# A change to a kernel

A Trainium2 kernel in raw Bass. Each change is traced through the code before it is run; then its result is given, and at the end why.

## The inputs

From the reference program:

~~~python
kernel_name = 'mk_prb_d1_jaxref_r8_d2275f'
_drawn_inputs = setup_inputs
def setup_inputs(seed: int=0):
    np.random.seed(seed)
    _w = jnp.asarray
    def _L0_attn_setup():
        import jax, jax.numpy as jnp
        import numpy as np
        B, S, E, H = (2, 256, 128, 8)
        DH = E // H
        F = DH // 2
        key = jax.random.key(seed)
        ks = jax.random.split(key, 7)
        sc = E ** (-0.5)
        return {'x': jax.random.normal(ks[0], (B, S, E), dtype=jnp.float32), 'Wq': jax.random.normal(ks[1], (E, E), dtype=jnp.float32) * sc, 'Wk': jax.random.normal(ks[2], (E, E), dtype=jnp.float32) * sc, 'Wv': jax.random.normal(ks[3], (E, E), dtype=jnp.float32) * sc, 'norm_w': jnp.ones((H, DH), dtype=jnp.float32), 'Wo': jax.random.normal(ks[4], (E, E), dtype=jnp.float32) * sc, 'bo': jnp.zeros((E,), dtype=jnp.float32), 'diff_weight': jnp.float32(0.2)}
    _L0_attn_in = _L0_attn_setup()
    def _L0_ffn_setup():
        import jax, jax.numpy as jnp
        import numpy as np
        D_MODEL, FF_DIM = (128, 256)
        N_SHARED, N_ROUTED, TOP_K = (1, 8, 2)
        BATCH, SEQ = (2, 256)
        key = jax.random.key(seed)
        ks = jax.random.split(key, 8)
        init = lambda k, shape: jax.random.normal(k, shape, jnp.float32) * 0.02
        x = jax.random.normal(ks[0], (BATCH, SEQ, D_MODEL), jnp.float32)
        Wg = init(ks[1], (D_MODEL, N_ROUTED))
        Ws1 = init(ks[2], (D_MODEL, FF_DIM))
        Ws3 = init(ks[3], (D_MODEL, FF_DIM))
        Ws2 = init(ks[4], (FF_DIM, D_MODEL))
        We1 = init(ks[5], (N_ROUTED, D_MODEL, FF_DIM))
        We3 = init(ks[6], (N_ROUTED, D_MODEL, FF_DIM))
        We2 = init(ks[7], (N_ROUTED, FF_DIM, D_MODEL))
        return {'x': x, 'Wg': Wg, 'Ws1': Ws1, 'Ws3': Ws3, 'Ws2': Ws2, 'We1': We1, 'We3': We3, 'We2': We2}
    _L0_ffn_in = _L0_ffn_setup()
    _d = {'L0_attn_x': _L0_attn_in['x'], 'L0_attn_Wq': _L0_attn_in['Wq'], 'L0_attn_Wk': _L0_attn_in['Wk'], 'L0_attn_Wv': _L0_attn_in['Wv'], 'L0_attn_norm_w': _L0_attn_in['norm_w'], 'L0_attn_Wo': _L0_attn_in['Wo'], 'L0_attn_bo': _L0_attn_in['bo'], 'L0_attn_diff_weight': _L0_attn_in['diff_weight'], 'L0_ffn_Wg': _L0_ffn_in['Wg'], 'L0_ffn_Ws1': _L0_ffn_in['Ws1'], 'L0_ffn_Ws3': _L0_ffn_in['Ws3'], 'L0_ffn_Ws2': _L0_ffn_in['Ws2'], 'L0_ffn_We1': _L0_ffn_in['We1'], 'L0_ffn_We3': _L0_ffn_in['We3'], 'L0_ffn_We2': _L0_ffn_in['We2']}
    _x0 = _d['L0_attn_x']
    _d['L0_attn_x'] = jax.random.normal(jax.random.fold_in(jax.random.key(seed), 1), (8, 512, 128), dtype=_x0.dtype)
    del _x0
    return _d
def setup_inputs(seed=0):
    import zlib
    import numpy as np
    out = dict(_drawn_inputs(seed))
    spreads = {'L0_attn_norm_w': (1.0, 0.2), 'L0_attn_bo': (0.0, 0.1)}
    factors = {'L0_ffn_Wg': 8.0,
     'L0_ffn_Ws1': 8.0,
     'L0_ffn_Ws3': 8.0,
     'L0_ffn_Ws2': 8.0,
     'L0_ffn_We1': 8.0,
     'L0_ffn_We3': 8.0,
     'L0_ffn_We2': 8.0}
    for name, (base, spread) in spreads.items():
        noise = np.random.default_rng([zlib.crc32(name.encode()), seed]).standard_normal(out[name].shape)
        drawn = base * np.exp(spread * noise) if base else spread * noise
        out[name] = jnp.asarray(drawn.astype(out[name].dtype))
    for name, factor in factors.items():
        out[name] = (out[name] * factor).astype(out[name].dtype)
    return out
~~~

## The kernel

This version passes the check below. Parts that the changes do not touch are left out, as marked.

~~~python
import concourse.bass as bass
from concourse import mybir
from contextlib import ExitStack
def differential_attention_moe_block(
    nc: bass.Bass,
    x_in: bass.AP,
    Wq: bass.AP,
    Wk: bass.AP,
    Wv: bass.AP,
    norm_w: bass.AP,
    Wo: bass.AP,
    bo: bass.AP,
    diff_weight: bass.AP,
    Wg: bass.AP,
    Ws1: bass.AP,
    Ws3: bass.AP,
    Ws2: bass.AP,
    We1: bass.AP,
    We3: bass.AP,
    We2: bass.AP,
    out: bass.AP,
):
# ... lines 23 to 25 left out
    ALU = mybir.AluOpType
    ACT = mybir.ActivationFunctionType
    AX = mybir.AxisListType.X
    BATCH, SEQ, D = x_in.shape
    H, DH = norm_w.shape
    MAPS = 2
    FD = DH // MAPS
    HM = H * MAPS
    E = We1.shape[0]
    FF = We1.shape[2]
    TOPK, SHARED = 2, 1
    P = 128
    QT = SEQ // P
    PARTS = 3
    TERMS = PARTS * PARTS * FD
    ROWS = TERMS + PARTS
    SCALE = float(FD) ** -0.5
    LN_EPS = 1e-5
    RMS_EPS = 2.0 ** -23
    GROUPS = HM // 4
    TILES = HM * QT
    UNITS = HM * QT // 2
    VW = 32
    NP = 8
    NHB = 4
    FC = FF // P
    CH = (E + SHARED) * FC
    RCH = E * FC
    NRW = 4
    NWB = 2
    LAG = 3
    EARLY = HM // 2
    LN_STEPS, TOP_STEPS, MS_STEPS, OE_STEPS = 7, 19, 5, 4 * QT + 4
    q_scr = nc.dram_tensor("q_scr", (2, PARTS, P, SEQ), bf16, kind="Internal").ap()
    k_scr = nc.dram_tensor("k_scr", (2, 2 * PARTS - 1, P, SEQ), bf16, kind="Internal").ap()
    m_scr = nc.dram_tensor("m_scr", (2, PARTS, HM, SEQ), bf16, kind="Internal").ap()
    w_scr = nc.dram_tensor("w_scr", (2, E * SEQ), f32, kind="Internal").ap()
    ctx = ExitStack()
    with ctx:
        def sb(name, shape, dt=f32):
            return ctx.enter_context(nc.sbuf_tensor(name, shape, dt))
        def pb(name, shape):
            return ctx.enter_context(nc.psum_tensor(name, shape, f32))
        def sem(name):
            return ctx.enter_context(nc.semaphore(name))
        ident = sb("ident", [P, P])
        ident_b = sb("ident_b", [P, P], bf16)
        wqkvT = sb("wqkvT", [P, 3, P])
        woT = sb("woT", [P, P])
        nw_col = sb("nw_col", [P, 1])
        bo_col = sb("bo_col", [P, 1])
        dw_col = sb("dw_col", [P, 1])
        ndw = sb("ndw", [P, 1])
        omd = sb("omd", [P, 1])
        wos = sb("wos", [P, 1])
        bos = sb("bos", [P, 1])
        wg = sb("wg", [P, E])
        w13h = sb("w13h", [P, E + SHARED, 2 * FF], f32r)
        w13l = sb("w13l", [P, E + SHARED, 2 * FF], f32r)
        w2h = sb("w2h", [P, E + SHARED, FC, D], f32r)
# ... lines 86 to 97 left out
        xl = [sb(f"xl{i}", [P, SEQ], f32r) for i in range(2)]
        qparts = sb("qparts", [P, PARTS, SEQ], bf16)
        kparts = sb("kparts", [P, PARTS, SEQ], bf16)
        ones_b = sb("ones_b", [PARTS, SEQ], bf16)
        qop = [sb(f"qop{i}", [ROWS, HM, SEQ], bf16) for i in range(2)]
        kop = [sb(f"kop{i}", [ROWS, HM, SEQ], bf16) for i in range(2)]
        vop = [sb(f"vop{i}", [P, QT, H, VW]) for i in range(2)]
        rowmax = sb("rowmax", [P, HM, QT])
        mpad = sb("mpad", [P, QT, P], bf16)
        mparts = mpad[:, :, 0:PARTS * HM].rearrange("p t (a m) -> p t a m", a=PARTS)
        mres = sb("mres", [P, QT, 2, HM])
        mrows = sb("mrows", [PARTS * HM, SEQ], bf16)
        probs = sb("probs", [P, NP, SEQ])
        oT = sb("oT", [P, GROUPS, SEQ])
        o_inv = sb("o_inv", [P, HM])
        o_sc = sb("o_sc", [P, HM, DH])
        o_n = sb("o_n", [P, QT, D])
        o_st = sb("o_st", [P, 2, QT])
# ... lines 116 to 123 left out
        sil = sb("sil", [P, 2, SEQ])
        w13 = sil
        hid = probs[:, 0:NHB, :]
        qres = probs[:, NP - 2, :]
        kres = probs[:, NP - 1, :]
        hh = sb("hh", [P, 2, SEQ], f32r)
        hl = sb("hl", [P, 2, SEQ], f32r)
        w2n = (E + SHARED) * FC * D
        w2 = probs[:, 0:-(-w2n // SEQ), :].rearrange("p a s -> p (a s)")[:, 0:w2n]\
            .rearrange("p (e c d) -> p e c d", c=FC, d=D)
        yT = nT
        res = sb("res", [P, QT, D])
        w_raw = res
        S = [pb(f"S{i}", [P, 2, SEQ]) for i in range(2)]
        ST = [pb(f"ST{i}", [P, SEQ]) for i in range(3)]
        O = pb("O", [P, SEQ])
        s_wraw, s_small, s_wbig = sem("w_raw_loaded"), sem("small_loaded"), sem("w_big_loaded")
        s_id, s_wT, s_wTc, s_const = sem("ident_set"), sem("wT_ready"), sem("wT_copied"), sem("const_steps")
        s_half, s_pad, s_v0, s_w13, s_kone = sem("half_set"), sem("pad_set"), sem("v_set"), sem("w13_split"), sem("k_ones_set")
        s_w13l = [sem(f"w13_loaded{n}") for n in range(NWB)]
        s_woT, s_w2s = sem("woT_ready"), sem("w2_scaled")
        s_xin, s_ln, s_xT, s_xTc, s_xs = sem("x_loaded"), sem("ln_steps"), sem("xT_ready"), sem("xT_copied"), sem("x_split")
        s_q, s_k, s_v, s_g = sem("q_ready"), sem("k_ready"), sem("v_ready"), sem("g_ready")
        s_q1, s_k1, s_vc, s_z = sem("q1_ready"), sem("k1_ready"), sem("v_copied"), sem("z_copied")
        s_qr, s_kr, s_q3, s_k3 = sem("q_res"), sem("k_res"), sem("q_split"), sem("k_split")
        s_qst, s_kst, s_ql, s_kl = sem("q_stored"), sem("k_stored"), [sem("q_loaded0"), sem("q_loaded1")], [sem("k_loaded0"), sem("k_loaded1")]
        s_eg, s_tk, s_rwT, s_rwc = sem("gate_exp"), sem("top_steps"), sem("rwT_ready"), sem("rwT_copied")
        s_rws, s_rwb = sem("rw_stored"), [sem(f"rw_loaded{n}") for n in range(NRW)]
        s_s, s_mx, s_ms, s_mT, s_mc = sem("s_ready"), sem("max_ready"), sem("max_split"), sem("mT_ready"), sem("m_copied")
        s_mst, s_ml = sem("m_stored"), sem("m_loaded")
        s_st, s_p, s_av, s_oe = sem("st_ready"), sem("probs_ready"), sem("av_done"), sem("o_copied")
        s_ot, s_on, s_nT, s_nc = sem("oT_ready"), sem("o_steps"), sem("nT_ready"), sem("nT_copied")
        s_h1, s_h3, s_si, s_hm, s_hw = sem("h1_ready"), sem("h3_ready"), sem("silu_ready"), sem("hid_ready"), sem("hidw_ready")
        s_y, s_wo, s_yc, s_u = sem("down_done"), sem("y_ready"), sem("y_copied"), sem("u_ready")
        s_rs, s_rp = sem("ln_pow"), sem("rms_pow")
        s_rank, s_warm, s_ones = sem("rank_set"), sem("table_warm"), sem("ones_set")
        s_hh, s_hl = sem("hh_ready"), sem("hl_ready")
        s_xr, s_out, s_ost = sem("xres_loaded"), sem("res_ready"), sem("out_stored")
        block = ctx.enter_context(nc.Block())
        def batches(eng, attend, ffn):
            attend(0, 0, more=True, behind=False)
            with eng.Fori(0, BATCH // 2 - 1) as i:
                for par in range(2):
                    ffn(2 * i + par, par, more=True, prep=True)
                    attend(2 * i + par + 1, 1 - par, more=True, behind=True)
            ffn(BATCH - 2, 0, more=True, prep=False)
            attend(BATCH - 1, 1, more=False, behind=True)
            ffn(BATCH - 1, 1, more=False, prep=False)
        @block.sync
        def _(sp):
            sp.dma_start(xin[:, :, :], x_in[0].rearrange("(t p) d -> p t d", p=P)).then_inc(s_xin, 16)
            for j, w in enumerate((Wq, Wk, Wv, Wo)):
                sp.dma_start(w_raw[:, j, :], w).then_inc(s_wraw, 16)
            sp.dma_start(nw_col[:, :], norm_w.rearrange("h (e o) -> (h e) o", o=1)).then_inc(s_small, 16)
            sp.dma_start(bo_col[:, :], bo.rearrange("(d o) -> d o", o=1)).then_inc(s_small, 16)
            sp.dma_start(dw_col[:, :], diff_weight.partition_broadcast(P)).then_inc(s_small, 16)
            sp.dma_start(wg[:, :], Wg).then_inc(s_small, 16)
            sp.dma_start(w2[:, 0, :, :], Ws2.rearrange("(c f) d -> f c d", f=P)).then_inc(s_wbig, 16)
            for c in range(FC):
                sp.dma_start(w2[:, 1:, c, :], We2[:, c * P:(c + 1) * P, :].rearrange("e f d -> f e d"))\
                  .then_inc(s_wbig, 16)
            def load_x(x):
                sp.wait_ge(s_ln, LN_STEPS * (x - 1) + 3)
                sp.dma_start(xin[:, :, :], x_in[x].rearrange("(t p) d -> p t d", p=P)).then_inc(s_xin, 16)
            def lay_qk(x, par):
                sp.wait_ge(s_q3, 3 * x + 3)
                sp.dma_start(q_scr[par].rearrange("a p t -> p a t"), qparts[:, :, :]).then_inc(s_qst, 16)
                sp.wait_ge(s_k3, 3 * x + 3)
                sp.dma_start(k_scr[par, 0:PARTS].rearrange("a p t -> p a t"), kparts[:, :, :]).then_inc(s_kst, 16)
                sp.dma_start(k_scr[par, PARTS:].rearrange("a p t -> p a t"), kparts[:, 0:PARTS - 1, :])\
                  .then_inc(s_kst, 16)
                R = PARTS * FD
                sp.wait_ge(s_qst, 16 * x + 16)
                for r in range(PARTS):
                    sp.dma_start(qop[par][r * R:(r + 1) * R, :, :],
                                 q_scr[par].rearrange("a (f m) t -> (a f) m t", m=HM)).then_inc(s_ql[par], 16)
                sp.wait_ge(s_kst, 32 * x + 32)
                for r in range(PARTS):
                    sp.dma_start(kop[par][r * R:(r + 1) * R, :, :],
                                 k_scr[par, r:r + PARTS].rearrange("a (f m) t -> (a f) m t", m=HM))\
                      .then_inc(s_kl[par], 16)
            def lay_m(n, par, m0=0, m1=HM):
                sp.wait_ge(s_mc, n + 1)
                sp.dma_start(m_scr[par].rearrange("a m t -> (a m) t"), mrows[:, :]).then_inc(s_mst, 16)
                sp.wait_ge(s_mst, 16 * n + 16)
                sp.dma_start(qop[par][TERMS:ROWS, m0:m1, :], m_scr[par, :, m0:m1, :]).then_inc(s_ml, 16)
            def store_rw(x, par):
                sp.wait_ge(s_rwc, x + 1)
                sp.dma_start(w_scr[par].rearrange("(e t) -> e t", e=E), rwT[:, :]).then_inc(s_rws, 16)
            def load_rw(x, par):
                sp.wait_ge(s_rws, 16 * x + 16)
                sp.wait_ge(s_hw, RCH * x)
                for e in range(NRW):
                    sp.dma_start(rwb[:, e, :], w_scr[par, e * SEQ:(e + 1) * SEQ].partition_broadcast(P))\
                      .then_inc(s_rwb[e], 16)
            def load_res(b):
                sp.dma_start(res[:, :, :], x_in[b].rearrange("(t p) d -> p t d", p=P)).then_inc(s_xr, 16)
            load_x(1)
            sp.wait_ge(s_ones, 1)
            for i in range(2):
                sp.dma_start(kop[i][TERMS:ROWS, :, :], ones_b[:, :].unsqueeze(1).to_broadcast([PARTS, HM, SEQ]))\
                  .then_inc(s_kone, 16)
            lay_qk(0, 0)
            lay_qk(1, 1)
            store_rw(0, 0)
            load_rw(0, 0)
            lay_m(0, 0, 0, EARLY)
            lay_m(1, 0, EARLY, HM)
            sp.wait_ge(s_wT, 1)
            load_res(0)
            def store_out(b):
                sp.wait_ge(s_out, b + 1)
                sp.dma_start(out[b].rearrange("(t p) d -> p t d", p=P), res[:, :, :]).then_inc(s_ost, 16)
            def attend(b, par, more, behind):
                if behind:
                    store_out(b - 1)
                    sp.wait_ge(s_ost, 16 * b)
                    load_res(b)
            def ffn(b, par, more, prep):
                if prep:
                    load_x(b + 2)
                if more:
                    store_rw(b + 1, 1 - par)
                    lay_m(b + 2, 1 - par)
                if prep:
                    sp.wait_ge(s_st, TILES * (b + 1))
                    lay_qk(b + 2, par)
                if more:
                    load_rw(b + 1, 1 - par)
# ... lines 253 to 256 left out
        def _(gp):
# ... lines 258 to 265 left out
            def split(x, n, s_res, s_parts, parts, r):
                if n == 0:
                    gp.wait_ge(s_res, x + 1)
                    nc.gpsimd.tensor_tensor(parts[:, 1, :], r, ones, ALU.mult).then_inc(s_parts, 1)
                if n == 1:
                    gp.wait_ge(s_parts, 3 * x + 1)
                    nc.gpsimd.tensor_tensor(r, r, parts[:, 1, :], ALU.subtract).then_inc(s_parts, 1)
                if n == 2:
                    gp.wait_ge(s_parts, 3 * x + 2)
                    nc.gpsimd.tensor_tensor(parts[:, 2, :], r, ones, ALU.mult).then_inc(s_parts, 1)
            def split_q(x, n):
                split(x, n, s_qr, s_q3, qparts, qres)
            def split_k(x, n):
                split(x, n, s_kr, s_k3, kparts, kres)
            def split_x(x, par):
                gp.wait_ge(s_xTc, x + 1)
                nc.gpsimd.tensor_tensor(xh[par][:, :], xT[:, :], ones, ALU.mult).then_inc(s_xs, 1)
                gp.wait_ge(s_xs, 2 * x + 1)
                nc.gpsimd.tensor_tensor(xl[par][:, :], xT[:, :], xh[par][:, :].bitcast(f32), ALU.subtract)\
                  .then_inc(s_xs, 1)
            def load_w13(e):
                for side, (ws, we) in enumerate(((Ws1, We1), (Ws3, We3))):
                    gp.dma_start(w13[:, e % NWB, side * FF:(side + 1) * FF], we[e - SHARED] if e else ws)\
                      .then_inc(s_w13l[e % NWB], 16)
            gp.wait_ge(s_half, 2)
            ones = one[:, :].to_broadcast([P, SEQ])
            def norm_pow(x):
                gp.wait_ge(s_ln, LN_STEPS * x + 6)
                nc.gpsimd.tensor_tensor(ln_s[:, 4, :], ln_s[:, 3, :], half[:, :], ALU.pow).then_inc(s_rs, 1)
            def rms_pow(b):
                gp.wait_ge(s_on, OE_STEPS * b + 4 * QT + 3)
                nc.gpsimd.tensor_tensor(o_st[:, 0, :], o_st[:, 1, :], half[:, :], ALU.pow).then_inc(s_rp, 1)
# ... lines 298 to 332 left out
            def attend(b, par, more, behind):
                pass
            def ffn(b, par, more, prep):
                for c in range(CH):
                    if prep and c == 3:
                        norm_pow(b + 2)
                    if c == 14:
                        rms_pow(b)
                    if c >= SHARED * FC:
                        e = c // FC - SHARED
                        if c % FC == 0:
                            gp.wait_ge(s_rwb[e % NRW], 16 * (E // NRW) * b + 16 * (e // NRW + 1))
                        gp.wait_ge(s_hm, CH * b + c + 1)
                        nc.gpsimd.tensor_tensor(hid[:, c % NHB, :], hid[:, c % NHB, :], rwb[:, e % NRW, :],
                                                ALU.mult).then_inc(s_hw, 1)
                    if prep and 8 <= c < 11:
                        split_q(b + 2, c - 8)
                    if prep and 11 <= c < 14:
                        split_k(b + 2, c - 11)
                if prep:
                    gp.wait_ge(s_h3, CH * (b + 1))
                    split_x(b + 2, par)
            batches(gp, attend, ffn)
        @block.scalar
        def _(act):
            def copy_xT(x):
                act.wait_ge(s_xT, x + 1)
                if x is not 0:
                    act.wait_ge(s_xs, 2 * x)
                    act.wait_ge(s_g, x)
                nc.scalar.activation(xT[:, :], ST[1][:, :], ACT.Copy).then_inc(s_xTc, 1)
            def copy_q(x):
                act.wait_ge(s_q, x + 1)
                if x is not 0:
                    act.wait_ge(s_qst, 16 * x)
                nc.scalar.activation(qparts[:, 0, :], ST[2][:, :], ACT.Copy).then_inc(s_q1, 1)
            def copy_k(x):
                act.wait_ge(s_k, x + 1)
                if x is not 0:
                    act.wait_ge(s_kst, 32 * x)
                nc.scalar.activation(kparts[:, 0, :], ST[0][:, :], ACT.Copy).then_inc(s_k1, 1)
            def copy_v(x, par):
                act.wait_ge(s_v, x + 1)
                nc.scalar.activation(vop[par][:, :, :, 0:DH],
                                     ST[1][:, :].rearrange("p (t h e) -> p t h e", t=QT, h=H),
                                     ACT.Copy).then_inc(s_vc, 1)
            def copy_z(x, bank):
                act.wait_ge(s_g, x + 1)
                nc.scalar.activation(zg[:, :, :].rearrange("p t e -> p (t e)"), ST[bank][:, 0:QT * E], ACT.Copy)\
                   .then_inc(s_z, 1)
            def gate_exp(x):
                act.wait_ge(s_z, x + 1)
                act.wait_ge(s_tk, TOP_STEPS * x)
                nc.scalar.activation(eg[:, :, :], zg[:, :, :], ACT.Exp, scale=-1.0).then_inc(s_eg, 1)
            def copy_rwT(x, bank=0):
                act.wait_ge(s_rwT, x + 1)
                act.wait_ge(s_rws, 16 * x)
                nc.scalar.activation(rwT[:, :], ST[bank][0:E, :], ACT.Copy).then_inc(s_rwc, 1)
            def copy_m(n, bank, first=False):
                act.wait_ge(s_mT, n + 1)
                if not first:
                    act.wait_ge(s_mst, 16 * n)
                nc.scalar.activation(mrows[:, :], bank[0:PARTS * HM, 0:SEQ // 2].bitcast(bf16), ACT.Copy)\
                   .then_inc(s_mc, 1)
            act.wait_ge(s_wT, 1)
            for j in range(2):
                nc.scalar.activation(wqkvT[:, j, :].rearrange("p (f m) -> p m f", m=HM),
                                     ST[0][:, j * P:(j + 1) * P].rearrange("p (m f) -> p m f", m=HM),
                                     ACT.Copy).then_inc(s_wTc, 1)
            nc.scalar.activation(wqkvT[:, 2, :], ST[0][:, 2 * P:3 * P], ACT.Copy).then_inc(s_wTc, 1)
            copy_xT(0)
            copy_q(0)
            copy_k(0)
            act.wait_ge(s_v0, 4)
            copy_v(0, 0)
            copy_z(0, 2)
            gate_exp(0)
            copy_xT(1)
            copy_q(1)
            copy_k(1)
            copy_v(1, 1)
            copy_z(1, 2)
            copy_rwT(0, 1)
            copy_m(0, ST[0], first=True)
            def warm(func):
                nc.scalar.activation(scrap[:, :], bos[:, 0:1], func).then_inc(s_warm, 1)
            def attend(b, par, more, behind):
                if not behind:
                    act.wait_ge(s_w2s, 3)
                for s in range(TILES):
                    if behind and s < 2:
                        act.wait_ge(s_hl, CH * b - 1 + s)
                    act.wait_ge(s_st, TILES * b + s + 1)
                    if s >= NP:
                        act.wait_ge(s_av, TILES * b + s - NP + 1)
                    nc.scalar.activation(probs[:, s % NP, :], ST[s % 3][:, :], ACT.Exp, scale=SCALE).then_inc(s_p, 1)
                    if more and s == 2:
                        gate_exp(b + 1)
                    if behind and s == 1:
                        copy_y(b - 1)
                    if not behind and s == 3:
                        copy_m(1, O)
                    if s % 16 == 4 and s > 16:
                        copy_o(b, s // 16 - 1)
                warm(ACT.Silu)
                copy_o(b, GROUPS - 1)
            def copy_y(b):
                act.wait_ge(s_wo, b + 1)
                nc.scalar.activation(yT[:, :], O[:, :], ACT.Identity, bias=bos[:, 0:1]).then_inc(s_yc, 1)
            def copy_o(b, g):
                act.wait_ge(s_av, TILES * b + 16 * (g + 1))
                nc.scalar.activation(oT[:, g, :], O[:, :], ACT.Copy).then_inc(s_oe, 1)
            def round_hid(b, c):
                if c < SHARED * FC:
                    act.wait_ge(s_hm, CH * b + c + 1)
                else:
                    act.wait_ge(s_hw, RCH * b + c - SHARED * FC + 1)
                if c >= 2:
                    act.wait_ge(s_y, CH * b + c - 1)
                nc.scalar.activation(hh[:, c % 2, :], hid[:, c % NHB, :], ACT.Copy).then_inc(s_hh, 1)
            def load_rw(b, par, e):
                act.wait_ge(s_hw, RCH * b + (e - NRW + 1) * FC)
                act.dma_start(rwb[:, e % NRW, :], w_scr[par, e * SEQ:(e + 1) * SEQ].partition_broadcast(P))\
                   .then_inc(s_rwb[e % NRW], 16)
            def ffn(b, par, more, prep):
                for c in range(CH):
                    if c >= 2:
                        round_hid(b, c - 2)
                    act.wait_ge(s_h1, CH * b + c + 1)
                    if c >= 2:
                        act.wait_ge(s_hm, CH * b + c - 1)
                    nc.scalar.activation(sil[:, c % 2, :], S[c % 2][:, 0, :], ACT.Silu).then_inc(s_si, 1)
                    e = c // 2 - SHARED + 2
                    if c % 2 == 0 and NRW <= e < E:
                        load_rw(b, par, e)
                    if more and c == 0:
                        copy_rwT(b + 1)
                    if more and c == 2:
                        copy_m(b + 2, ST[1])
                    if prep:
                        if c == 5:
                            copy_xT(b + 2)
                        if c == 6:
                            copy_q(b + 2)
                        if c == 7:
                            copy_k(b + 2)
                        if c == 9:
                            copy_v(b + 2, par)
                        if c == 11:
                            copy_z(b + 2, 1)
                    if c == 15:
                        act.wait_ge(s_nT, b + 1)
                        nc.scalar.activation(nT[:, :], ST[2][:, :], ACT.Copy).then_inc(s_nc, 1)
                round_hid(b, CH - 2)
                round_hid(b, CH - 1)
                if more:
                    warm(ACT.Exp)
                else:
                    copy_y(b)
            batches(act, attend, ffn)
        @block.vector
        def _(dve):
            V = nc.vector
            def step(ins, s, n):
                ins.then_inc(s, 1)
                dve.wait_ge(s, n)
            def per_tile(col, width):
                return col.unsqueeze(2).to_broadcast([P, col.shape[1], width])
            def chained(makes, s, at, waits):
                def link(n, make):
                    def run():
                        if n:
                            dve.wait_ge(s, at + n)
                        if n in waits:
                            waits[n]()
                        make().then_inc(s, 1)
                    return run
                return [link(n, make) for n, make in enumerate(makes)]
            def norm_steps(x, first=False):
                def loaded():
                    dve.wait_ge(s_xin, 16 * x + 16)
                def free():
                    if not first:
                        dve.wait_ge(s_xT, x)
                def rooted():
                    dve.wait_ge(s_rs, x + 1)
# ... lines 519 to 527 left out
            def residue(x, s_first, s_done, s_parts, parts, r, bank):
                dve.wait_ge(s_first, x + 1)
                if x is not 0:
                    dve.wait_ge(s_parts, 3 * x)
                V.tensor_tensor(r, ST[bank][:, :], parts[:, 0, :], ALU.subtract).then_inc(s_done, 1)
            def top_steps(x):
                at = TOP_STEPS * x
                T = [tk[:, n, :, :] for n in range(9)]
                C = [tks[:, n, :] for n in range(8)]
                def st(n, make):
                    def run():
                        if n == 1:
                            dve.wait_ge(s_eg, x + 1)
                        else:
                            dve.wait_ge(s_tk, at + n - 1)
                        if n == TOP_STEPS and x is not 0:
                            dve.wait_ge(s_rwT, x)
                        make().then_inc(s_tk, 1)
                    return run
# ... lines 547 to 570 left out
            def row_max(x, u):
                dve.wait_ge(s_s, UNITS * x + u + 1)
                V.reduce_max(rowmax[:, u // 2, u % 2 * 2:u % 2 * 2 + 2], S[u % 2][:, :, :], AX).then_inc(s_mx, 1)
            def split_max(n, x, m0=0, m1=HM, first=False):
                def reduced():
                    if first:
                        dve.wait_ge(s_pad, 1)
                    else:
                        dve.wait_ge(s_mT, n)
                    dve.wait_ge(s_mx, UNITS * x + 2 * m1)
                m = rowmax[:, m0:m1, :].rearrange("p m t -> p t m")
                part = [mparts[:, :, a, m0:m1] for a in range(PARTS)]
                left = [mres[:, :, a, m0:m1] for a in range(PARTS - 1)]
                return chained([
                    lambda: V.tensor_scalar(part[0], m, -1.0, None, ALU.mult),
# ... lines 586 to 590 left out
            V.memset(ones_b[:, :], 1.0).then_inc(s_ones, 1)
            for run in norm_steps(0, first=True):
                run()
            dve.wait_ge(s_small, 64)
# ... lines 595 to 601 left out
            for run in norm1[:3]:
                run()
            residue(0, s_q1, s_qr, s_q3, qparts, qres, 2)
            residue(0, s_k1, s_kr, s_k3, kparts, kres, 0)
            for n, part in ((1, 1), (3, 2)):
                dve.wait_ge(s_kr if n == 1 else s_k3, 1 if n == 1 else 2)
                V.tensor_copy(kparts[:, part, :], kres).then_inc(s_k3, 1)
                if n == 1:
                    dve.wait_ge(s_k3, 1)
                    V.tensor_tensor(kres, kres, kparts[:, 1, :], ALU.subtract).then_inc(s_k3, 1)
            for run in norm1[3:]:
                run()
# ... lines 614 to 617 left out
            top = top_steps(0)
            early = split_max(0, 0, 0, EARLY, first=True)
            for u in range(UNITS):
                row_max(0, u)
                if u < TOP_STEPS:
                    top[u]()
                if u == 5:
                    residue(1, s_q1, s_qr, s_q3, qparts, qres, 2)
                if u == 7:
                    residue(1, s_k1, s_kr, s_k3, kparts, kres, 0)
                if 0 <= u - 2 * EARLY - 2 < MS_STEPS:
                    early[u - 2 * EARLY - 2]()
            for run in split_max(1, 0, EARLY, HM):
                run()
            def residual(b):
                dve.wait_ge(s_u, b + 1)
                dve.wait_ge(s_xr, 16 * b + 16)
                V.tensor_tensor(res[:, :, :].rearrange("p t d -> p (t d)"), O[:, :],
                                res[:, :, :].rearrange("p t d -> p (t d)"), ALU.add).then_inc(s_out, 1)
            def attend(b, par, more, behind):
                if more:
                    top = top_steps(b + 1)
                    for u in range(UNITS):
                        row_max(b + 1, u)
                        if behind and u == 1:
                            residual(b - 1)
                        if 4 <= u < 4 + TOP_STEPS:
                            top[u - 4]()
                elif behind:
                    residual(b - 1)
            def unpack_o(b, t):
                o = ST[(2, 0)[t % 2]][:, :].rearrange("p (m c) -> p m c", m=HM)
                second = o_inv[:, :].rearrange("p (h i) -> p h i", i=MAPS)[:, :, 1:2]
                both = o_sc[:, :, :].rearrange("p (h i) e -> p h i e", i=MAPS)
                return [
                    lambda: V.reciprocal(o_inv[:, :].unsqueeze(2), o[:, :, DH:DH + 1]),
                    lambda: V.tensor_scalar(second, second, ndw[:, 0:1], None, ALU.mult),
                    lambda: V.tensor_tensor(o_sc[:, :, :], o[:, :, 0:DH], per_tile(o_inv[:, :], DH), ALU.mult),
                    lambda: V.tensor_tensor(o_n[:, t, :].rearrange("p (h e) -> p h e", h=H), both[:, :, 0, :],
                                            both[:, :, 1, :], ALU.add),
                ]
            def o_steps(b):
                def transposed(t):
                    return lambda: dve.wait_ge(s_ot, QT * b + t + 1)
                def rooted():
                    dve.wait_ge(s_rp, b + 1)
# ... lines 664 to 671 left out
            SIDE = {0: [("n", 0), ("n", 1)], 1: [("n", 2), ("n", 3)],
# ... lines 673 to 677 left out
            def rest_hid(b, c):
                dve.wait_ge(s_hh, CH * b + c + 1)
                if c >= 2:
                    dve.wait_ge(s_y, CH * b + c - 1)
                V.tensor_tensor(hl[:, c % 2, :], hid[:, c % NHB, :], hh[:, c % 2, :].bitcast(f32), ALU.subtract)\
                 .then_inc(s_hl, 1)
            def ffn(b, par, more, prep):
                norm = norm_steps(b + 2) if prep else None
                o = o_steps(b)
                if more:
                    for run in split_max(b + 2, b + 1):
                        run()
                for c in range(CH):
# ... lines 691 to 701 left out
                    if prep and c == 7:
                        residue(b + 2, s_q1, s_qr, s_q3, qparts, qres, 2)
                    if prep and c == 8:
                        residue(b + 2, s_k1, s_kr, s_k3, kparts, kres, 0)
                rest_hid(b, CH - 2)
                rest_hid(b, CH - 1)
# ... lines 708 to 710 left out
        def _(pe):
            mm, tr = nc.tensor.matmul, nc.tensor.transpose
            def tiles_T(dst, src, idn, s):
                for t in range(QT):
                    last = tr(dst[:, t * P:(t + 1) * P], src(t), idn)
                last.then_inc(s, 1)
            def do_xT(x, bank):
                pe.wait_ge(s_ln, LN_STEPS * x + LN_STEPS)
                tiles_T(ST[bank][:, :], lambda t: xn[:, t, :], ident[:, :], s_xT)
            def project(x, j, bank, s):
                pe.wait_ge(s_xTc, x + 1)
                mm(ST[bank][:, :], wqkvT[:, j, :], xT[:, :], start=True, stop=True).then_inc(s, 1)
            def do_v(x, bank):
                for t in range(QT):
                    last = mm(ST[bank][:, t * P:(t + 1) * P], xT[:, t * P:(t + 1) * P], wqkvT[:, 2, :],
                              start=True, stop=True)
                last.then_inc(s_v, 1)
            def do_g(x, bank):
                for t in range(QT):
                    last = mm(ST[bank][:, t * E:(t + 1) * E], xT[:, t * P:(t + 1) * P], wg[:, :],
                              start=True, stop=True)
                last.then_inc(s_g, 1)
            def do_rwT(x, bank=0):
                pe.wait_ge(s_tk, TOP_STEPS * x + TOP_STEPS)
                tiles_T(ST[bank][0:E, :], lambda t: rw[:, t, :], ident[:, :], s_rwT)
            def do_mT(n, bank):
                pe.wait_ge(s_ms, MS_STEPS * n + MS_STEPS)
                tiles_T(bank[:, 0:SEQ // 2].bitcast(bf16), lambda t: mpad[:, t, :], ident_b[:, :], s_mT)
            def score_unit(x, par, u, half, first=False):
                if half == 0 and (u >= 2 or not first):
                    pe.wait_ge(s_mx, UNITS * x + u - 1)
                t = u % 2 * 2 + half
                ins = mm(S[u % 2][:, half, :], qop[par][0:TERMS, u // 2, t * P:(t + 1) * P],
                         kop[par][0:TERMS, u // 2, :], start=True, stop=True)
                if half == 1:
                    ins.then_inc(s_s, 1)
            pe.wait_ge(s_id, 4)
            pe.wait_ge(s_wraw, 64)
            for j in range(4):
                last = tr(ST[0][:, j * P:(j + 1) * P], w_raw[:, j, :], ident[:, :])
            last.then_inc(s_wT, 1)
            do_xT(0, 1)
            pe.wait_ge(s_wTc, 3)
            project(0, 0, 2, s_q)
            pe.wait_ge(s_woT, 1)
            project(0, 1, 0, s_k)
            do_v(0, 1)
            pe.wait_ge(s_small, 64)
            pe.wait_ge(s_qr, 1)
            do_g(0, 2)
            pe.wait_ge(s_ql[0], 48)
            pe.wait_ge(s_kl[0], 48)
            for u in range(UNITS):
                for half in range(2):
                    score_unit(0, 0, u, half, first=True)
                if u == 1:
                    pe.wait_ge(s_vc, 1)
                    do_xT(1, 1)
                if u == 3:
                    pe.wait_ge(s_z, 1)
                    project(1, 0, 2, s_q)
                if u == 5:
                    pe.wait_ge(s_kr, 1)
                    project(1, 1, 0, s_k)
                if u == 7:
                    do_v(1, 1)
                if u == 9:
                    pe.wait_ge(s_qr, 2)
                    do_g(1, 2)
                if u == TOP_STEPS + 2:
                    pe.wait_ge(s_vc, 2)
                    do_rwT(0, 1)
                if u == 2 * EARLY + MS_STEPS + 3:
                    pe.wait_ge(s_kr, 2)
                    do_mT(0, ST[0])
            def finish(b):
                pe.wait_ge(s_yc, b + 1)
                tiles_T(O[:, :], lambda t: yT[:, t * P:(t + 1) * P], ident[:, :], s_u)
            def score_tile(b, par, s, more):
                if s == 0:
                    pe.wait_ge(s_rwc, b + 1)
                if s == 0 and more:
                    pe.wait_ge(s_vc, b + 2)
                    pe.wait_ge(s_z, b + 2)
                if s >= 3:
                    pe.wait_ge(s_p, TILES * b + s - 2)
                m, t = s // (4 * QT) * 4 + s % 4, s // 4 % QT
                mm(ST[s % 3][:, :], kop[par][:, m, t * P:(t + 1) * P], qop[par][:, m, :],
                   start=True, stop=True).then_inc(s_st, 1)
                if more:
                    score_unit(b + 1, 1 - par, s // 2, s % 2)
            def start_attend(b, par, more, behind, s):
                if s == 0:
                    pe.wait_ge(s_kone, 32)
                    pe.wait_ge(s_ml, 16 * b + (32 if behind else 16))
                    if more:
                        pe.wait_ge(s_ql[1 - par], 24 * (b + par) + 48)
                        pe.wait_ge(s_kl[1 - par], 24 * (b + par) + 48)
                score_tile(b, par, s, more)
            def attend(b, par, more, behind):
                pe.wait_ge(s_vc, b + 1)
                if not behind:
                    for s in range(3):
                        start_attend(b, par, more, behind, s)
                for quad in range(GROUPS * QT + 1):
                    if quad < GROUPS * QT:
                        for s in range(4 * quad, 4 * quad + 4):
                            if not behind and s == EARLY * QT:
                                pe.wait_ge(s_ml, 32)
                            if s >= 3:
                                score_tile(b, par, s, more)
                    if quad == 0 and not behind:
                        do_mT(1, O)
                    if quad == 0 and behind:
                        finish(b - 1)
                    if quad:
                        g, t = divmod(quad - 1, QT)
                        if quad == 1 and behind:
                            pe.wait_ge(s_out, b)
                        if quad == 1 and not behind:
                            pe.wait_ge(s_mc, 2)
                        if t == 0 and g:
                            pe.wait_ge(s_oe, GROUPS * b + g)
                        for j in range(4):
                            s = 4 * (quad - 1) + j
                            pe.wait_ge(s_p, TILES * b + s + 1)
                            mm(O[VW * j:VW * (j + 1), :], vop[par][:, t, (4 * g + j) // MAPS, :],
                               probs[:, s % NP, :], start=(t == 0), stop=(t == QT - 1),
                               tile_position=(0, VW * j)).then_inc(s_av, 1)
            def do_oT(b, t, bank):
                for g in range(GROUPS):
                    last = tr(ST[bank][:, g * P:(g + 1) * P], oT[:, g, t * P:(t + 1) * P], ident[:, :])
                last.then_inc(s_ot, 1)
            def down(b, c):
                pe.wait_ge(s_hl, CH * b + c + 1)
                wh, wl = w2h[:, c // FC, c % FC, :], w2l[:, c // FC, c % FC, :]
                mm(O[:, :], wh, hh[:, c % 2, :], start=(c == 0), stop=False)
                mm(O[:, :], wh, hl[:, c % 2, :], start=False, stop=False)
                mm(O[:, :], wl, hh[:, c % 2, :], start=False, stop=False).then_inc(s_y, 1)
            def ffn(b, par, more, prep):
                pe.wait_ge(s_p, TILES * (b + 1))
# ... lines 852 to 854 left out
                for c in range(CH):
# ... lines 856 to 859 left out
                    for side, s in ((0, s_h1), (1, s_h3)):
                        at = slice(side * FF + c % FC * P, side * FF + c % FC * P + P)
                        dst = S[c % 2][:, side, :]
                        mm(dst, w13h[:, c // FC, at], xh[par][:, :], start=True, stop=False)
                        mm(dst, w13h[:, c // FC, at], xl[par][:, :], start=False, stop=False)
                        mm(dst, w13l[:, c // FC, at], xh[par][:, :], start=False, stop=True).then_inc(s, 1)
                    if c >= LAG:
                        down(b, c - LAG)
# ... lines 868 to 907 left out
                for c in range(CH - LAG, CH):
                    if more:
# ... lines 910 to 912 left out
                        if s == 2:
                            pe.wait_ge(s_nc, b + 1)
                            pe.wait_ge(s_hm, CH * (b + 1))
                        start_attend(b + 1, 1 - par, prep, True, s)
                    down(b, c)
                pe.wait_ge(s_nc, b + 1)
                mm(O[:, :], woT[:, :], nT[:, :], start=False, stop=True).then_inc(s_wo, 1)
            batches(pe, attend, ffn)
            finish(BATCH - 1)
_INS = ['L0_attn_x', 'L0_attn_Wq', 'L0_attn_Wk', 'L0_attn_Wv', 'L0_attn_norm_w', 'L0_attn_Wo', 'L0_attn_bo',
        'L0_attn_diff_weight', 'L0_ffn_Wg', 'L0_ffn_Ws1', 'L0_ffn_Ws3', 'L0_ffn_Ws2', 'L0_ffn_We1', 'L0_ffn_We3',
        'L0_ffn_We2']
def kernel(**inputs):
    import numpy as np
    import concourse.bacc as bacc
    from concourse.bass_utils import run_bass_kernel_spmd
    nc = bacc.Bacc("TRN2", target_bir_lowering=False, num_devices=1)
    arrays, args = {}, []
    for name in _INS:
# ... lines 932 to 935 left out
        args.append(nc.dram_tensor(f"in_{name}", a.shape, mybir.dt.from_np(a.dtype), kind="ExternalInput").ap())
    shape = inputs['L0_attn_x'].shape
    args.append(nc.dram_tensor("out_x", shape, mybir.dt.float32, kind="ExternalOutput").ap())
# ... lines 939 to 942 left out
~~~

## The check

Each version is built for the chip and then run in the instruction-level simulator with its race detector on. The run must end, and the outputs must be finite and agree with the reference within bounds. A version can fail by a data race, a semaphore race, a deadlock, NaN or inf, wrong values, a read of memory that it has not written, or a refusal by the build. The simulator fills memory that was never written with NaN and refuses most reads of bytes that still belong to an earlier tile.

## Change 1, to the kernel above

~~~diff
--- before.py
+++ after.py
@@ -54,10 +54,9 @@
     NRW = 4
     NWB = 2
     LAG = 3
+    QKD = 16 * PARTS * PARTS
     EARLY = HM // 2
     LN_STEPS, TOP_STEPS, MS_STEPS, OE_STEPS = 7, 19, 5, 4 * QT + 4
-    q_scr = nc.dram_tensor("q_scr", (2, PARTS, P, SEQ), bf16, kind="Internal").ap()
-    k_scr = nc.dram_tensor("k_scr", (2, 2 * PARTS - 1, P, SEQ), bf16, kind="Internal").ap()
     m_scr = nc.dram_tensor("m_scr", (2, PARTS, HM, SEQ), bf16, kind="Internal").ap()
     w_scr = nc.dram_tensor("w_scr", (2, E * SEQ), f32, kind="Internal").ap()
     ctx = ExitStack()
@@ -146,7 +145,7 @@
         s_q, s_k, s_v, s_g = sem("q_ready"), sem("k_ready"), sem("v_ready"), sem("g_ready")
         s_q1, s_k1, s_vc, s_z = sem("q1_ready"), sem("k1_ready"), sem("v_copied"), sem("z_copied")
         s_qr, s_kr, s_q3, s_k3 = sem("q_res"), sem("k_res"), sem("q_split"), sem("k_split")
-        s_qst, s_kst, s_ql, s_kl = sem("q_stored"), sem("k_stored"), [sem("q_loaded0"), sem("q_loaded1")], [sem("k_loaded0"), sem("k_loaded1")]
+        s_ql, s_kl = [sem("q_loaded0"), sem("q_loaded1")], [sem("k_loaded0"), sem("k_loaded1")]
         s_eg, s_tk, s_rwT, s_rwc = sem("gate_exp"), sem("top_steps"), sem("rwT_ready"), sem("rwT_copied")
         s_rws, s_rwb = sem("rw_stored"), [sem(f"rw_loaded{n}") for n in range(NRW)]
         s_s, s_mx, s_ms, s_mT, s_mc = sem("s_ready"), sem("max_ready"), sem("max_split"), sem("mT_ready"), sem("m_copied")
@@ -186,22 +185,18 @@
                 sp.wait_ge(s_ln, LN_STEPS * (x - 1) + 3)
                 sp.dma_start(xin[:, :, :], x_in[x].rearrange("(t p) d -> p t d", p=P)).then_inc(s_xin, 16)
             def lay_qk(x, par):
-                sp.wait_ge(s_q3, 3 * x + 3)
-                sp.dma_start(q_scr[par].rearrange("a p t -> p a t"), qparts[:, :, :]).then_inc(s_qst, 16)
-                sp.wait_ge(s_k3, 3 * x + 3)
-                sp.dma_start(k_scr[par, 0:PARTS].rearrange("a p t -> p a t"), kparts[:, :, :]).then_inc(s_kst, 16)
-                sp.dma_start(k_scr[par, PARTS:].rearrange("a p t -> p a t"), kparts[:, 0:PARTS - 1, :])\
-                  .then_inc(s_kst, 16)
-                R = PARTS * FD
-                sp.wait_ge(s_qst, 16 * x + 16)
-                for r in range(PARTS):
-                    sp.dma_start(qop[par][r * R:(r + 1) * R, :, :],
-                                 q_scr[par].rearrange("a (f m) t -> (a f) m t", m=HM)).then_inc(s_ql[par], 16)
-                sp.wait_ge(s_kst, 32 * x + 32)
-                for r in range(PARTS):
-                    sp.dma_start(kop[par][r * R:(r + 1) * R, :, :],
-                                 k_scr[par, r:r + PARTS].rearrange("a (f m) t -> (a f) m t", m=HM))\
-                      .then_inc(s_kl[par], 16)
+                for a in range(PARTS):
+                    sp.wait_ge(s_q1 if a == 0 else s_q3, x + 1 if a == 0 else 3 * x + 2 * a - 1)
+                    for r in range(PARTS):
+                        at = (a * PARTS + r) * FD
+                        sp.dma_start(qop[par][at:at + FD, :, :], qparts[:, a, :])\
+                          .then_inc(s_ql[par], 16)
+                for a in range(PARTS):
+                    sp.wait_ge(s_k1 if a == 0 else s_k3, x + 1 if a == 0 else 3 * x + 2 * a - 1)
+                    for r in range(PARTS):
+                        at = (r * PARTS + a) * FD
+                        sp.dma_start(kop[par][at:at + FD, :, :], kparts[:, a, :])\
+                          .then_inc(s_kl[par], 16)
             def lay_m(n, par, m0=0, m1=HM):
                 sp.wait_ge(s_mc, n + 1)
                 sp.dma_start(m_scr[par].rearrange("a m t -> (a m) t"), mrows[:, :]).then_inc(s_mst, 16)
@@ -355,21 +350,21 @@
             batches(gp, attend, ffn)
         @block.scalar
         def _(act):
-            def copy_xT(x):
+            def copy_xT(x, first=False):
                 act.wait_ge(s_xT, x + 1)
-                if x is not 0:
+                if not first:
                     act.wait_ge(s_xs, 2 * x)
                     act.wait_ge(s_g, x)
                 nc.scalar.activation(xT[:, :], ST[1][:, :], ACT.Copy).then_inc(s_xTc, 1)
-            def copy_q(x):
+            def copy_q(x, par, first=False):
                 act.wait_ge(s_q, x + 1)
-                if x is not 0:
-                    act.wait_ge(s_qst, 16 * x)
+                if not first:
+                    act.wait_ge(s_ql[1 - par], QKD // 2 * (x + par))
                 nc.scalar.activation(qparts[:, 0, :], ST[2][:, :], ACT.Copy).then_inc(s_q1, 1)
-            def copy_k(x):
+            def copy_k(x, par, first=False):
                 act.wait_ge(s_k, x + 1)
-                if x is not 0:
-                    act.wait_ge(s_kst, 32 * x)
+                if not first:
+                    act.wait_ge(s_kl[1 - par], QKD // 2 * (x + par))
                 nc.scalar.activation(kparts[:, 0, :], ST[0][:, :], ACT.Copy).then_inc(s_k1, 1)
             def copy_v(x, par):
                 act.wait_ge(s_v, x + 1)
@@ -400,16 +395,16 @@
                                      ST[0][:, j * P:(j + 1) * P].rearrange("p (m f) -> p m f", m=HM),
                                      ACT.Copy).then_inc(s_wTc, 1)
             nc.scalar.activation(wqkvT[:, 2, :], ST[0][:, 2 * P:3 * P], ACT.Copy).then_inc(s_wTc, 1)
-            copy_xT(0)
-            copy_q(0)
-            copy_k(0)
+            copy_xT(0, first=True)
+            copy_q(0, 0, first=True)
+            copy_k(0, 0, first=True)
             act.wait_ge(s_v0, 4)
             copy_v(0, 0)
             copy_z(0, 2)
             gate_exp(0)
             copy_xT(1)
-            copy_q(1)
-            copy_k(1)
+            copy_q(1, 1)
+            copy_k(1, 1)
             copy_v(1, 1)
             copy_z(1, 2)
             copy_rwT(0, 1)
@@ -473,9 +468,9 @@
                         if c == 5:
                             copy_xT(b + 2)
                         if c == 6:
-                            copy_q(b + 2)
+                            copy_q(b + 2, par)
                         if c == 7:
-                            copy_k(b + 2)
+                            copy_k(b + 2, par)
                         if c == 9:
                             copy_v(b + 2, par)
                         if c == 11:
@@ -758,8 +753,8 @@
             pe.wait_ge(s_small, 64)
             pe.wait_ge(s_qr, 1)
             do_g(0, 2)
-            pe.wait_ge(s_ql[0], 48)
-            pe.wait_ge(s_kl[0], 48)
+            pe.wait_ge(s_ql[0], QKD)
+            pe.wait_ge(s_kl[0], QKD)
             for u in range(UNITS):
                 for half in range(2):
                     score_unit(0, 0, u, half, first=True)
@@ -804,8 +799,8 @@
                     pe.wait_ge(s_kone, 32)
                     pe.wait_ge(s_ml, 16 * b + (32 if behind else 16))
                     if more:
-                        pe.wait_ge(s_ql[1 - par], 24 * (b + par) + 48)
-                        pe.wait_ge(s_kl[1 - par], 24 * (b + par) + 48)
+                        pe.wait_ge(s_ql[1 - par], QKD // 2 * (b + par) + QKD)
+                        pe.wait_ge(s_kl[1 - par], QKD // 2 * (b + par) + QKD)
                 score_tile(b, par, s, more)
             def attend(b, par, more, behind):
                 pe.wait_ge(s_vc, b + 1)
~~~

### Trace

1. Hunks in order.
 - Constants: `QKD = 16 * PARTS * PARTS` = 144 is new; DRAM scratch `q_scr` and `k_scr` go.
 - Semaphores: `s_qst` and `s_kst` go; `s_ql` and `s_kl` stay, one per parity.
 - `lay_qk`: two-stage store and load becomes nine direct SBUF-to-SBUF DMAs for q and nine for k, from `qparts`/`kparts` into `qop[par]`/`kop[par]`, waiting on `s_q1`/`s_q3` and `s_k1`/`s_k3`.
 - Scalar `copy_xT`, `copy_q`, `copy_k`: `x is not 0` becomes `not first`; the reuse waits move to `s_ql[1 - par]` and `s_kl[1 - par]`.
 - Scalar prologue and `ffn`: call sites gain `par` and `first`.
 - Tensor prologue and `start_attend`: thresholds 48 and 24 become 144 and 72.

2. Sizes. `norm_w` gives H = 8, and D = 128 gives DH = 16, so FD = 8, HM = 16, TERMS = 72, ROWS = 75, SEQ = 512, TILES = 64, BATCH = 8. The largest row start is (2*3+2)*8 = 64, ending at 72. Rows 72 to 74 belong to `lay_m` and the ones load and are not touched. SBUF tensors do not change, so no space sum is needed.

3. Do the terms still pair up? Before, row block r*3+a held q part a and k part (r+a) mod 3, nine pairs. Now q uses `at = (a * PARTS + r) * FD`, so block i*3+j holds q part i; k uses `at = (r * PARTS + a) * FD`, so block i*3+j holds k part j. Blocks 0 to 8 give (0,0),(0,1),(0,2),(1,0)...(2,2). All nine pairs appear once; only summation order differs. Every row 0 to 71 of each operand is written.

4. Does the reshaping keep element order? The destination is `qop[par][at:at+FD, :, :]`, shape [8, 16, 512]; the source is `qparts[:, a, :]`, [128, 512]. Source partition p = f*16+m follows the weight layout `"p (f m) -> p m f"` in `wqkvT`. Flattened, (f, m, t) on both sides agree at 65,536 elements, and each destination partition receives sixteen source partitions. Both sides take partitions from dim 0 alone, and the destination's later dims step inside the row, as the Trainium skill's DMA page demands. That page chooses the engine count k from the largest number up to 16 dividing both slowest dims, here 8 and 128, so k = 8, with the sequencer adding the other 8: each DMA still totals 16. Descriptors of 1 KiB number far below 65,535 per engine. The Trainium skill does not say whether the builder insists on equal shapes rather than equal counts; this stays as the residual doubt.

5. Are parts finished when each DMA starts? For a = 0 the wait is `s_q1 >= x + 1`, raised by the Activation write of `qparts[:, 0, :]`. For a = 1 it is 3x+1: `split` n = 0 writes part 1 and raises it. For a = 2 it is 3x+3: n = 1 raises 3x+2 for the residue, n = 2 writes part 2 and raises 3x+3. For k at x = 0 the vector loop raises 1 for part 1, 2 for the subtraction, 3 for part 2. Same numbering, so each producer is waited on by its own completion.

6. Can a part be overwritten while a DMA still reads it? `copy_q(x, par)` waits `s_ql[1 - par] >= 72 * (x + par)`.
 - x = 1, par = 1: `s_ql[0] >= 144`, the nine loads of x = 0.
 - x = 2, par = 0: `s_ql[1] >= 144`, x = 1.
 - x = 3, par = 1: `s_ql[0] >= 288`, x = 0 and 2.
 - x = 7, par = 1: `s_ql[0] >= 576`, x = 0, 2, 4, 6.
 Each is the full count of all DMAs issued on that semaphore so far, so the DMA page's caution about in-flight DMAs sharing a semaphore does not bite: no intermediate count is awaited. Parts 1 and 2 follow by the chain `copy_q` → `s_q1` → `residue` → `s_qr` → `split`. The k side is identical with `s_kl`.

7. Could later increments meet an earlier wait? The next DMAs on `s_ql[p]` are for x+2. They need `s_q1 >= x + 3`, which follows `copy_q(x+1)` on the strict-FIFO Activation queue, whose wait is on that semaphore. The tensor wait for x precedes the score tiles that `sp.wait_ge(s_st, TILES * (b + 1))` demands. Increments and waits are ordered.

8. Are the operands free when overwritten? In `ffn`, `lay_qk(b + 2, par)` sits behind `s_st >= 64(b+1)`, hence all score tiles of batch b, the last readers of `qop[par]` and `kop[par]`; the score units came in the preceding attend. This wait remains above the first new DMA. For x = 0 and x = 1 there are no earlier readers.

9. Tensor waits. Prologue: 144 on both. `start_attend` at b = 0, par = 0: `s_ql[1] >= 144` for x = 1. At b = 1, par = 1: 72*2+144 = 288 on `s_ql[0]`, x = 0 and 2. At b = 6, par = 0: 72*6+144 = 576 on `s_ql[1]`, x = 1, 3, 5, 7. All exact.

10. The residues alias `probs` slots 6 and 7. Does the exponential still come after the last split read? The a = 2 DMA waits on 3x+3, so 144 counts imply the split finished; the tensor engine waits on that before its tiles, then `s_st` releases Activation. The removed store carried this edge and the new load keeps it.

11. Deadlock? At start SP needs `s_q1`, `s_q3`, `s_k1`, `s_k3` for x = 0. Activation does `copy_q(0)` and `copy_k(0)` with `first=True`, so no wait on loads. PE stops for 144 before its loop, then `do_xT(1, 1)` at u = 1 leads to `copy_q(1, 1)`, whose counts have already arrived. In the loop, `copy_q(b + 2, par)` needs loads of b+1, which PE required in attend(b). No cycle. Left-out lines of `ffn`, `norm_steps` and the prologues are not judged.

12. `copy_xT`: only x = 0 passes `first=True`; x = 1 keeps `s_xs >= 2` and `s_g >= 1`. In the Fori, x is an expression and the waits remain as before.

13. Forecast. The riskiest new access is the direct read of `qparts`/`kparts`, closed by `act.wait_ge(s_ql[1 - par], QKD // 2 * (x + par))` and its k twin; the only open doubt is acceptance of differing DMA shapes. No printed line yields a fault, so a pass is expected.

Verdict before the run: it passes the check (chance of passing: 83 in 100).

### Result

The version passed the check.

## Why change 1 passed

A near version failed with a semaphore race:

~~~text
SemaphoreRace: PE (I-4248) waits for semaphore $135 q_loaded0 >= 48, which can be met by SP (I-70) (incremented it to 16), SP (I-71) (incremented it to 32), SP (I-72) (incremented it to 48) and also by SP (I-74) (incremented it to 64), SP (I-75) (incremented it to 80), SP (I-76) (incremented it to 96): on hardware the wait may pass after either.
~~~

From that version to this one (the hunks that bear on the fault; 2 others are left out):

~~~diff
--- before.py
+++ after.py
@@ -55,8 +55,7 @@
     NWB = 2
     LAG = 3
+    QKD = 16 * PARTS * PARTS
     EARLY = HM // 2
     LN_STEPS, TOP_STEPS, MS_STEPS, OE_STEPS = 7, 19, 5, 4 * QT + 4
-    q_scr = nc.dram_tensor("q_scr", (2, PARTS, P, SEQ), bf16, kind="Internal").ap()
-    k_scr = nc.dram_tensor("k_scr", (2, 2 * PARTS - 1, P, SEQ), bf16, kind="Internal").ap()
     m_scr = nc.dram_tensor("m_scr", (2, PARTS, HM, SEQ), bf16, kind="Internal").ap()
     w_scr = nc.dram_tensor("w_scr", (2, E * SEQ), f32, kind="Internal").ap()
@@ -352,19 +351,19 @@
         @block.scalar
         def _(act):
-            def copy_xT(x):
+            def copy_xT(x, first=False):
                 act.wait_ge(s_xT, x + 1)
-                if x is not 0:
+                if not first:
                     act.wait_ge(s_xs, 2 * x)
                     act.wait_ge(s_g, x)
                 nc.scalar.activation(xT[:, :], ST[1][:, :], ACT.Copy).then_inc(s_xTc, 1)
-            def copy_q(x):
+            def copy_q(x, par, first=False):
                 act.wait_ge(s_q, x + 1)
-                if x is not 0:
-                    act.wait_ge(s_qst, 16 * x)
+                if not first:
+                    act.wait_ge(s_ql[1 - par], QKD // 2 * (x + par))
                 nc.scalar.activation(qparts[:, 0, :], ST[2][:, :], ACT.Copy).then_inc(s_q1, 1)
-            def copy_k(x):
+            def copy_k(x, par, first=False):
                 act.wait_ge(s_k, x + 1)
-                if x is not 0:
-                    act.wait_ge(s_kst, 32 * x)
+                if not first:
+                    act.wait_ge(s_kl[1 - par], QKD // 2 * (x + par))
                 nc.scalar.activation(kparts[:, 0, :], ST[0][:, :], ACT.Copy).then_inc(s_k1, 1)
             def copy_v(x, par):
@@ -405,6 +404,6 @@
             gate_exp(0)
             copy_xT(1)
-            copy_q(1)
-            copy_k(1)
+            copy_q(1, 1)
+            copy_k(1, 1)
             copy_v(1, 1)
             copy_z(1, 2)
@@ -470,7 +469,7 @@
                             copy_xT(b + 2)
                         if c == 6:
-                            copy_q(b + 2)
+                            copy_q(b + 2, par)
                         if c == 7:
-                            copy_k(b + 2)
+                            copy_k(b + 2, par)
                         if c == 9:
                             copy_v(b + 2, par)
@@ -755,6 +754,6 @@
             pe.wait_ge(s_qr, 1)
             do_g(0, 2)
-            pe.wait_ge(s_ql[0], 48)
-            pe.wait_ge(s_kl[0], 48)
+            pe.wait_ge(s_ql[0], QKD)
+            pe.wait_ge(s_kl[0], QKD)
             for u in range(UNITS):
                 for half in range(2):
@@ -801,6 +800,6 @@
                     pe.wait_ge(s_ml, 16 * b + (32 if behind else 16))
                     if more:
-                        pe.wait_ge(s_ql[1 - par], 24 * (b + par) + 48)
-                        pe.wait_ge(s_kl[1 - par], 24 * (b + par) + 48)
+                        pe.wait_ge(s_ql[1 - par], QKD // 2 * (b + par) + QKD)
+                        pe.wait_ge(s_kl[1 - par], QKD // 2 * (b + par) + QKD)
                 score_tile(b, par, s, more)
             def attend(b, par, more, behind):
~~~

The change turns three loads per operand and batch into nine, so each semaphore now rises by 9 * 16 = 144 per batch of its parity. It could most easily break at a threshold that still names a partial count. `pe.wait_ge(s_ql[0], QKD)` and `QKD // 2 * (b + par) + QKD` keep it right: 144 at the start, then 288 for b = 1 and 576 for b = 6, each the full total issued so far.

The near version kept `pe.wait_ge(s_ql[0], 48)`. Its message shows SP (I-70), (I-71), (I-72) raising `q_loaded0` to 48 while (I-74), (I-75), (I-76) go on to 96, so other DMAs of the same batch can meet the wait. The DMA skill page gives the rule behind it: two DMAs in flight on one semaphore can fill an intermediate count before the earlier data lands.

The second place is reuse of `qparts` and `kparts`, now read directly by the loads. `act.wait_ge(s_ql[1 - par], QKD // 2 * (x + par))` and its k twin hold the next copy until all nine loads landed. The near version waited there on `s_qst` and `s_kst`, which the new `lay_qk` no longer raises; its run did not report that wait, so the consequence is not run.

On a chip. No chip run of this version is shown, and a pass in the simulator leaves that open.

The trace in hindsight. The forecast was right. Steps 6 and 9 decided it: every wait on `s_ql` names a full total, 144, 288, 432 or 576, recounted from nine DMAs of 16.

Step 9's "576 on `s_ql[1]`, x = 1, 3, 5, 7" holds: four batches of 144 give 576.

The doubt in steps 4 and 13 about shapes [8, 16, 512] against [128, 512] is settled for build and simulator: accepted, with right values. Step 11 left the left-out lines of `ffn`, `norm_steps` and the prologues unjudged and said so.

To carry over. When one load on a semaphore is split into more DMAs, recompute every wait on it as the full total issued so far, unless the increments it leaves out are ordered after the wait or after the increments it counts, and check that waits guarding reuse of the source buffer move to the semaphore its new reader raises.
